# Embedding tower: wider couple visits on narrow tiles, split id load, and finer hand-offs through the MLP

A Trainium2 kernel in raw Bass, reviewed for correctness before it was run.

## The reference

~~~python
import numpy as np
import jax
import jax.numpy as jnp
def _softmax(x, axis=-1):
    return jax.nn.softmax(x, axis=axis)
def _gelu(x):
    return jax.nn.gelu(x, approximate=True)
def _silu(x):
    return jax.nn.silu(x)
def _sigmoid(x):
    return jax.nn.sigmoid(x)
def _layernorm(x, axis=-1, eps=1e-05):
    m = jnp.mean(x, axis=axis, keepdims=True)
    v = jnp.var(x, axis=axis, keepdims=True)
    return (x - m) / jnp.sqrt(v + eps)
def _scatter_add(tgt, idx, src, axis=0):
    return tgt.at[idx].add(src)
def _segment_sum(src, seg, n):
    return jax.ops.segment_sum(src, seg, n)
kernel_name = 'mk_dlrm_tower_d1_rec_r8_a5f555'
def setup_inputs(seed: int=0):
    np.random.seed(seed)
    _w = jnp.asarray
    def _rec_inputs():
        import jax
        import jax.numpy as jnp
        _tk = jax.random.key(seed)
        dense_ctx = jax.random.normal(jax.random.fold_in(_tk, 190), (2048, 16), jnp.float32)
        ids = jnp.stack([jax.random.randint(jax.random.fold_in(_tk, 200 + f), (2048,), 0, v, jnp.int32) for f, v in enumerate([1000, 125000, 1250, 12500, 12500, 1250, 1000, 1000, 12500, 12500, 125000, 12500, 125000, 12500, 1250, 1000, 1250, 1250, 12500, 1000, 12500, 1000, 1000, 1000, 1000, 1000, 1250, 1250, 1000, 1000, 1000, 1000])], axis=1)
        tbl_0 = 0.05 * jax.random.normal(jax.random.fold_in(_tk, 500 + 0), (1000, 64), jnp.float32)
        tbl_1 = 0.05 * jax.random.normal(jax.random.fold_in(_tk, 500 + 1), (125000, 64), jnp.float32)
        tbl_2 = 0.05 * jax.random.normal(jax.random.fold_in(_tk, 500 + 2), (1250, 64), jnp.float32)
        tbl_3 = 0.05 * jax.random.normal(jax.random.fold_in(_tk, 500 + 3), (12500, 64), jnp.float32)
        tbl_4 = 0.05 * jax.random.normal(jax.random.fold_in(_tk, 500 + 4), (12500, 64), jnp.float32)
        tbl_5 = 0.05 * jax.random.normal(jax.random.fold_in(_tk, 500 + 5), (1250, 64), jnp.float32)
        tbl_6 = 0.05 * jax.random.normal(jax.random.fold_in(_tk, 500 + 6), (1000, 64), jnp.float32)
        tbl_7 = 0.05 * jax.random.normal(jax.random.fold_in(_tk, 500 + 7), (1000, 64), jnp.float32)
        tbl_8 = 0.05 * jax.random.normal(jax.random.fold_in(_tk, 500 + 8), (12500, 64), jnp.float32)
        tbl_9 = 0.05 * jax.random.normal(jax.random.fold_in(_tk, 500 + 9), (12500, 64), jnp.float32)
        tbl_10 = 0.05 * jax.random.normal(jax.random.fold_in(_tk, 500 + 10), (125000, 64), jnp.float32)
        tbl_11 = 0.05 * jax.random.normal(jax.random.fold_in(_tk, 500 + 11), (12500, 64), jnp.float32)
        tbl_12 = 0.05 * jax.random.normal(jax.random.fold_in(_tk, 500 + 12), (125000, 64), jnp.float32)
        tbl_13 = 0.05 * jax.random.normal(jax.random.fold_in(_tk, 500 + 13), (12500, 64), jnp.float32)
        tbl_14 = 0.05 * jax.random.normal(jax.random.fold_in(_tk, 500 + 14), (1250, 64), jnp.float32)
        tbl_15 = 0.05 * jax.random.normal(jax.random.fold_in(_tk, 500 + 15), (1000, 64), jnp.float32)
        tbl_16 = 0.05 * jax.random.normal(jax.random.fold_in(_tk, 500 + 16), (1250, 64), jnp.float32)
        tbl_17 = 0.05 * jax.random.normal(jax.random.fold_in(_tk, 500 + 17), (1250, 64), jnp.float32)
        tbl_18 = 0.05 * jax.random.normal(jax.random.fold_in(_tk, 500 + 18), (12500, 64), jnp.float32)
        tbl_19 = 0.05 * jax.random.normal(jax.random.fold_in(_tk, 500 + 19), (1000, 64), jnp.float32)
        tbl_20 = 0.05 * jax.random.normal(jax.random.fold_in(_tk, 500 + 20), (12500, 64), jnp.float32)
        tbl_21 = 0.05 * jax.random.normal(jax.random.fold_in(_tk, 500 + 21), (1000, 64), jnp.float32)
        tbl_22 = 0.05 * jax.random.normal(jax.random.fold_in(_tk, 500 + 22), (1000, 64), jnp.float32)
        tbl_23 = 0.05 * jax.random.normal(jax.random.fold_in(_tk, 500 + 23), (1000, 64), jnp.float32)
        tbl_24 = 0.05 * jax.random.normal(jax.random.fold_in(_tk, 500 + 24), (1000, 64), jnp.float32)
        tbl_25 = 0.05 * jax.random.normal(jax.random.fold_in(_tk, 500 + 25), (1000, 64), jnp.float32)
        tbl_26 = 0.05 * jax.random.normal(jax.random.fold_in(_tk, 500 + 26), (1250, 64), jnp.float32)
        tbl_27 = 0.05 * jax.random.normal(jax.random.fold_in(_tk, 500 + 27), (1250, 64), jnp.float32)
        tbl_28 = 0.05 * jax.random.normal(jax.random.fold_in(_tk, 500 + 28), (1000, 64), jnp.float32)
        tbl_29 = 0.05 * jax.random.normal(jax.random.fold_in(_tk, 500 + 29), (1000, 64), jnp.float32)
        tbl_30 = 0.05 * jax.random.normal(jax.random.fold_in(_tk, 500 + 30), (1000, 64), jnp.float32)
        tbl_31 = 0.05 * jax.random.normal(jax.random.fold_in(_tk, 500 + 31), (1000, 64), jnp.float32)
        _rk = jax.random.fold_in(_tk, 7)
        W_top1 = 0.0428746 * jax.random.normal(jax.random.fold_in(_tk, 801), (544, 512), jnp.float32)
        W_top2 = 0.0441942 * jax.random.normal(jax.random.fold_in(_tk, 802), (512, 256), jnp.float32)
        W_top3 = 0.0625 * jax.random.normal(jax.random.fold_in(_tk, 803), (256, 1), jnp.float32)
        b_top1 = jnp.zeros((512,), jnp.float32)
        b_top2 = jnp.zeros((256,), jnp.float32)
        return (dense_ctx, ids, tbl_0, tbl_1, tbl_2, tbl_3, tbl_4, tbl_5, tbl_6, tbl_7, tbl_8, tbl_9, tbl_10, tbl_11, tbl_12, tbl_13, tbl_14, tbl_15, tbl_16, tbl_17, tbl_18, tbl_19, tbl_20, tbl_21, tbl_22, tbl_23, tbl_24, tbl_25, tbl_26, tbl_27, tbl_28, tbl_29, tbl_30, tbl_31, W_top1, b_top1, W_top2, b_top2, W_top3)
    dense_ctx, ids, tbl_0, tbl_1, tbl_2, tbl_3, tbl_4, tbl_5, tbl_6, tbl_7, tbl_8, tbl_9, tbl_10, tbl_11, tbl_12, tbl_13, tbl_14, tbl_15, tbl_16, tbl_17, tbl_18, tbl_19, tbl_20, tbl_21, tbl_22, tbl_23, tbl_24, tbl_25, tbl_26, tbl_27, tbl_28, tbl_29, tbl_30, tbl_31, W_top1, b_top1, W_top2, b_top2, W_top3 = _rec_inputs()
    def _L0_rec_setup():
        import jax, jax.numpy as jnp
        import numpy as np
        B, F, D = (512, 32, 64)
        II, JJ = np.triu_indices(F, k=1)
        P = II.shape[0]
        key = jax.random.key(seed)
        kx, kk = jax.random.split(key)
        x = jax.random.normal(kx, (B, F, D), dtype=jnp.float32)
        kernels = jax.random.normal(kk, (P, D, D), dtype=jnp.float32) * 0.001
        return {'x': x, 'kernels': kernels}
    _L0_rec_all = _L0_rec_setup()
    _L0_rec_in = {k: v for k, v in _L0_rec_all.items() if k in ('kernels',)}
    del _L0_rec_all
    return {'dense_ctx': dense_ctx, 'ids': ids, 'tbl_0': tbl_0, 'tbl_1': tbl_1, 'tbl_2': tbl_2, 'tbl_3': tbl_3, 'tbl_4': tbl_4, 'tbl_5': tbl_5, 'tbl_6': tbl_6, 'tbl_7': tbl_7, 'tbl_8': tbl_8, 'tbl_9': tbl_9, 'tbl_10': tbl_10, 'tbl_11': tbl_11, 'tbl_12': tbl_12, 'tbl_13': tbl_13, 'tbl_14': tbl_14, 'tbl_15': tbl_15, 'tbl_16': tbl_16, 'tbl_17': tbl_17, 'tbl_18': tbl_18, 'tbl_19': tbl_19, 'tbl_20': tbl_20, 'tbl_21': tbl_21, 'tbl_22': tbl_22, 'tbl_23': tbl_23, 'tbl_24': tbl_24, 'tbl_25': tbl_25, 'tbl_26': tbl_26, 'tbl_27': tbl_27, 'tbl_28': tbl_28, 'tbl_29': tbl_29, 'tbl_30': tbl_30, 'tbl_31': tbl_31, 'W_top1': W_top1, 'b_top1': b_top1, 'W_top2': W_top2, 'b_top2': b_top2, 'W_top3': W_top3, 'L0_rec_kernels': _L0_rec_in['kernels']}
def reference(dense_ctx, ids, tbl_0, tbl_1, tbl_2, tbl_3, tbl_4, tbl_5, tbl_6, tbl_7, tbl_8, tbl_9, tbl_10, tbl_11, tbl_12, tbl_13, tbl_14, tbl_15, tbl_16, tbl_17, tbl_18, tbl_19, tbl_20, tbl_21, tbl_22, tbl_23, tbl_24, tbl_25, tbl_26, tbl_27, tbl_28, tbl_29, tbl_30, tbl_31, W_top1, b_top1, W_top2, b_top2, W_top3, L0_rec_kernels):
    import jax
    import jax.numpy as jnp
    def _L0_rec_ref(x, kernels):
        import jax, jax.numpy as jnp
        import numpy as np
        B, F, D = (512, 32, 64)
        II, JJ = np.triu_indices(F, k=1)
        P = II.shape[0]
        z = jnp.sum(x, axis=-1)
        xi = x[:, II, :]
        xj = x[:, JJ, :]
        outer = jnp.einsum('bpd,pde,bpe->bp', xi, kernels, xj)
        return jnp.concatenate([z, outer], axis=1)
    e = jnp.stack([tbl_0[ids[:, 0]], tbl_1[ids[:, 1]], tbl_2[ids[:, 2]], tbl_3[ids[:, 3]], tbl_4[ids[:, 4]], tbl_5[ids[:, 5]], tbl_6[ids[:, 6]], tbl_7[ids[:, 7]], tbl_8[ids[:, 8]], tbl_9[ids[:, 9]], tbl_10[ids[:, 10]], tbl_11[ids[:, 11]], tbl_12[ids[:, 12]], tbl_13[ids[:, 13]], tbl_14[ids[:, 14]], tbl_15[ids[:, 15]], tbl_16[ids[:, 16]], tbl_17[ids[:, 17]], tbl_18[ids[:, 18]], tbl_19[ids[:, 19]], tbl_20[ids[:, 20]], tbl_21[ids[:, 21]], tbl_22[ids[:, 22]], tbl_23[ids[:, 23]], tbl_24[ids[:, 24]], tbl_25[ids[:, 25]], tbl_26[ids[:, 26]], tbl_27[ids[:, 27]], tbl_28[ids[:, 28]], tbl_29[ids[:, 29]], tbl_30[ids[:, 30]], tbl_31[ids[:, 31]]], axis=1)
    z = _L0_rec_ref(e, L0_rec_kernels)
    z = z.reshape(z.shape[0], -1)
    h = jnp.concatenate([z, dense_ctx], axis=1)
    h = jnp.maximum(h @ W_top1 + b_top1, 0.0)
    h = jnp.maximum(h @ W_top2 + b_top2, 0.0)
    y = h @ W_top3
    return y
_drawn_inputs = setup_inputs
def setup_inputs(seed=0):
    import zlib
    import numpy as np
    out = dict(_drawn_inputs(seed))
    spreads = {'b_top1': (0.0, 0.1), 'b_top2': (0.0, 0.1)}
    factors = {'L0_rec_kernels': 64.0}
    for name, (base, spread) in spreads.items():
        noise = np.random.default_rng([zlib.crc32(name.encode()), seed]).standard_normal(out[name].shape)
        drawn = base * np.exp(spread * noise) if base else spread * noise
        out[name] = jnp.asarray(drawn.astype(out[name].dtype))
    for name, factor in factors.items():
        out[name] = (out[name] * factor).astype(out[name].dtype)
    return out
~~~

## The kernel before

This version passed the check below.

~~~python
import concourse.bass as bass
from concourse import mybir
from contextlib import ExitStack
P = 128
BATCH, FIELDS, DIM = 2048, 32, 64
DENSE = 16
N1, N2 = 512, 256
COUPLES = FIELDS // 2
TILE = 512
WIDTHS = [128, 128, 256, 512, 512, 512]
TILES = len(WIDTHS)
GATHER_SLOTS = 8
XT_SLOTS = 20
FIRST_EXTRA = XT_SLOTS
EXTRAS = 4
Y_SLOTS = 3
GROUP_SLOTS = [4] * TILES
PROD_SLOTS = 8
SETS = COUPLES // 4
QUADRANTS = 4
STRIPS = 16
J1, J2 = N1 // P, N2 // P
K_CHUNKS = [2, 4, 8, 8, 8, 8, 8, 8, 8, 8, 8, 8, 8, 8, 8, 8, 6]
def steps_of_tile():
    steps = []
    for k in range(COUPLES):
        if k == COUPLES - 1:
            steps += [("inner", SETS - 1, n) for n in range(3)]
        steps += [("pair", k, m) for m in range(k - k % 2)]
        if k % 4 == 0 and k:
            steps += [("inner", k // 4 - 1, n) for n in range(3)]
    return steps
def inner_units(s, n):
    a, b, c, d, e, f, g, h = range(8 * s, 8 * s + 8)
    return [((a, (c, d)), (h, (e, f))),
            ((c, (b, d)), (f, (e, g))),
            ((g, (e, h)), (b, (a, d)))][n]
def units_of(step):
    kind, k, m = step
    if kind == "pair":
        return (2 * k, (2 * m, 2 * m + 1)), (2 * k + 1, (2 * m, 2 * m + 1))
    return inner_units(k, m)
STEPS = steps_of_tile()
N_STEPS = len(STEPS)
UNITS = 2 * N_STEPS
CHUNKS = -(-N_STEPS // (2 * STRIPS))
CHUNK_STEPS = 2 * STRIPS
PAIRS = FIELDS * (FIELDS - 1) // 2
assert sum(WIDTHS) == BATCH and 4 * UNITS // 2 >= PAIRS and sum(K_CHUNKS) == N_STEPS
def step_at(*step):
    return STEPS.index(step)
def k_chunk(d):
    c = 0
    while d >= sum(K_CHUNKS[:c + 1]):
        c += 1
    return c
def pack(t):
    return TILE // WIDTHS[t]
def groups(t):
    size = GROUP_SLOTS[t] * pack(t)
    return list(range(0, N_STEPS, size)) + [N_STEPS]
def group_number(t, d):
    return sum(len(groups(before)) - 1 for before in range(t)) + d // (GROUP_SLOTS[t] * pack(t))
def ends_chunk(t, g):
    end = groups(t)[g + 1]
    return end == N_STEPS or end % CHUNK_STEPS == 0
assert all(P % pack(t) == 0 and N_STEPS % pack(t) == 0 and CHUNK_STEPS % (GROUP_SLOTS[t] * pack(t)) == 0
           for t in range(TILES))
def unit_place(u):
    r = u % (QUADRANTS * STRIPS)
    return r % QUADRANTS, r // QUADRANTS
def last_step_of_couple(k):
    out = 0
    for d, (kind, a, b) in enumerate(STEPS):
        if kind == "pair" and k in (a, b) or kind == "inner" and a == k // 4:
            out = d
    return out
def first_step_of_couple(k):
    return min(d for d, (kind, a, _) in enumerate(STEPS) if kind == "pair" and a >= k)
def rowsets(t):
    return WIDTHS[t] // P
def first_block(t):
    return sum(WIDTHS[:t]) // P
AHEAD = 6
PAIR_STEPS = [8, 20, 36, 56, 72, 84, 100, 116]
PAUSED_TILES = 1
MLP_STEPS = (0, 8, 16, 24)
def first_tile_work():
    work = {d: [] for d in range(N_STEPS)}
    p = pack(0)
    for k in range(COUPLES):
        d = first_step_of_couple(k)
        d = d if k <= 8 else d - 3 if k < COUPLES - 1 else step_at("inner", SETS - 1, 0) - 9
        work[d // p * p].append(("couple", 0, k))
    for s, d in enumerate((first_step_of_couple(4), step_at("inner", 1, 0) - 6, step_at("inner", 2, 0) - 8,
                           step_at("inner", SETS - 1, 0) - 7)):
        work[d // p * p].append(("extra", 0, s))
    for j in range(0, AHEAD, 2):
        work[N_STEPS - 2 * (AHEAD - j)].append(("couples", 1, j))
    work[N_STEPS - 2 * AHEAD - 4].append(("fields", 0, 0))
    return work
def later_tile_work(t):
    work = {d: [] for d in range(N_STEPS)}
    p = pack(t)
    for j, d in enumerate(PAIR_STEPS):
        n = COUPLES * t + AHEAD + 2 * j
        if n < COUPLES * TILES:
            work[d // p * p].append(("couples", *divmod(n, COUPLES)))
        if AHEAD + 2 * j == COUPLES - 2:
            work[d // p * p + 4].append(("fields", t, 0))
    for d, what in zip(MLP_STEPS, (("mlp1", t - 1, 0), ("mlp1", t - 1, 1), ("mlp2", t - 1, 0), ("mlp3", t - 1, 0))):
        work[groups(t)[1] + d].append(what)
    work[0].append(("extra", t, 0))
    for s in range(1, SETS):
        work[(step_at("inner", s - 1, 2) + 10) // p * p].append(("extra", t, s))
    return work
def plan(t):
    work = first_tile_work() if t == 0 else later_tile_work(t)
    order = []
    for d in range(N_STEPS):
        order += work[d]
        order.append(("step", t, d))
        if d + 1 in groups(t):
            g = groups(t).index(d + 1) - 1
            if g > 0:
                order.append(("sum", t, g - 1))
            elif t > 0:
                order.append(("sum", t - 1, len(groups(t - 1)) - 2))
    if t == TILES - 1:
        order.append(("sum", t, len(groups(t)) - 2))
        order += [("mlp1", t, 0), ("mlp1", t, 1), ("mlp2", t, 0), ("mlp3", t, 0)]
    return order
PLAN = [what for t in range(TILES) for what in plan(t)]
Y_ORDER = [what for what in PLAN if what[0] not in ("sum", "extra") and (what[0] != "step" or what[2] % pack(what[1]) == 0)]
Y_USES = {what: u for u, what in enumerate(Y_ORDER)}
def runs_of(t):
    runs, d = [], 0
    while d < N_STEPS:
        (kind, k, m), n = STEPS[d], 1
        if d % pack(t) < pack(t) - 1 and kind == "pair" and STEPS[d + 1] == ("pair", k, m + 1):
            n = 1 + (slot_of(t, m + 1) == slot_of(t, m) + 1)
        runs.append((d, n))
        d += n
    return runs
def y_use(kind, t, n):
    return Y_USES[(kind, t, n // pack(t) * pack(t) if kind == "step" else n)]
def copy_use(t, k):
    for what in (("couple", t, k), ("couples", t, k), ("couples", t, k - 1)):
        if what in Y_USES:
            return Y_USES[what]
def act_uses_through(u):
    return sum(what[0] != "step" for what in Y_ORDER[:u + 1])
def copied(t, k):
    return act_uses_through(copy_use(t, k))
GATHER_LEAD = 56
STEPS_BEFORE = {}
_steps = 0
for _what in PLAN:
    STEPS_BEFORE[_what] = _steps
    _steps += _what[0] == "step"
FULL_STEPS = [0]
for _t in range(TILES):
    for _d in range(N_STEPS):
        FULL_STEPS.append(FULL_STEPS[-1] + WIDTHS[_t] / TILE)
def steps_before_gather(t, k, i):
    what = Y_ORDER[copy_use(t, k)]
    goal = FULL_STEPS[STEPS_BEFORE[what]] - GATHER_LEAD + i + 2 * rowsets(t) * (k - what[2])
    return sum(done <= goal for done in FULL_STEPS) - 1 if goal > 0 else 0
def slot_of(t, k):
    return (COUPLES * t + k) % XT_SLOTS
def slots_of(t, step):
    kind, k, m = step
    if kind == "pair":
        return slot_of(t, m), slot_of(t, m)
    return [(slot_of(t, 4 * k + 1), slot_of(t, 4 * k + 2)),
            (FIRST_EXTRA, FIRST_EXTRA + 2), (FIRST_EXTRA + 1, FIRST_EXTRA + 3)][m]
def tower_program(nc, dense, ids, tables, pair_k, w1, w1z, b1, w2, b2, w3, out):
    f32, i32 = mybir.dt.float32, mybir.dt.int32
    ACT = mybir.ActivationFunctionType
    ALU = mybir.AluOpType
    with ExitStack() as ctx:
        def sb(name, shape, dt=f32):
            return ctx.enter_context(nc.sbuf_tensor(name, shape, dt))
        def bank(name, shape):
            return ctx.enter_context(nc.psum_tensor(name, shape, f32))
        def sem(name):
            return ctx.enter_context(nc.semaphore(name))
        kw = sb("kw", [P, N_STEPS, P])
        xt = sb("xt", [P, XT_SLOTS + EXTRAS, TILE])
        prod = sb("prod", [P, PROD_SLOTS, 2 * TILE])
        rows = sb("rows", [P, GATHER_SLOTS, TILE // P, 2, DIM])
        h_in = sb("h_in", [P, CHUNKS, TILE])
        z_rows = sb("z_rows", [P, TILE // P, 2, DIM])
        z_in = sb("z_in", [P, TILE])
        h1 = sb("h1", [P, J1, TILE])
        h2 = sb("h2", [P, J2, TILE])
        w1_sb = sb("w1_sb", [P, CHUNKS, N1])
        w1z_sb = sb("w1z_sb", [P, N1])
        w2_sb = sb("w2_sb", [P, J1, N2])
        w3_sb = sb("w3_sb", [P, J2])
        b1_sb = sb("b1_sb", [P, J1])
        b2_sb = sb("b2_sb", [P, J2])
        ids_sb = sb("ids_sb", [P, BATCH // P, FIELDS], i32)
        ident = sb("ident", [P, P])
        spare = sb("spare", [P, 2 * P])
        ones_strip = sb("ones_strip", [P, 62])
        y_banks = [bank(f"y{i}", [P, 2, TILE]) for i in range(Y_SLOTS)]
        accs = [bank(f"acc{i}", [P, TILE]) for i in range(2)]
        ids_loaded = sem("ids_loaded")
        ident_zeroed = sem("ident_zeroed")
        strip_zeroed = sem("strip_zeroed")
        consts_made = sem("consts_made")
        z_rows_zeroed = sem("z_rows_zeroed")
        k_loaded = [sem(f"k_loaded{c}") for c in range(len(K_CHUNKS))]
        gathered = [sem(f"gathered{s}") for s in range(GATHER_SLOTS)]
        extra_made = sem("extra_made")
        y_full = sem("y_full")
        y_read = sem("y_read")
        act_read = sem("act_read")
        summed = sem("summed")
        acc_read = sem("acc_read")
        paused = sem("paused")
        fields_summed = sem("fields_summed")
        fields_doubled = sem("fields_doubled")
        dense_loaded = sem("dense_loaded")
        small_loaded = sem("small_loaded")
        weights_loaded = sem("weights_loaded")
        out_stored = sem("out_stored")
        block = ctx.enter_context(nc.Block())
        def y_part(t, d, n=1):
            u, w, i = y_use("step", t, d), WIDTHS[t], d % pack(t)
            y = y_banks[u % Y_SLOTS][:, :, i * w:(i + n) * w]
            return y if n == 1 else y.rearrange("p h (s b) -> p s h b", s=n)
        def prod_part(t, d, n=1):
            w, i = WIDTHS[t], d % (GROUP_SLOTS[t] * pack(t))
            slot = PROD_SLOTS // 2 * (group_number(t, d) % 2) + i // pack(t)
            first = i % pack(t) * 2 * w
            part = prod[:, slot, first:first + 2 * n * w]
            return part.rearrange("p (h b) -> p h b", h=2) if n == 1 else part.rearrange("p (s h b) -> p s h b", s=n, h=2)
        def couple(t, k):
            return COUPLES * t + k
        def rows_in(n):
            return sum(16 * 2 * rowsets(m // COUPLES) for m in range(n % GATHER_SLOTS, n + 1, GATHER_SLOTS))
        @block.gpsimd
        def _(pool):
            pool.memset(ident[:], 0.0).then_inc(ident_zeroed, 1)
            pool.wait_ge(ident_zeroed, 1)
            pool.affine_select(out=ident[:], in_=ident[:], compare_op=ALU.not_equal, fill=1.0, base=0,
                               pattern=[[-1, P]], channel_multiplier=1).then_inc(consts_made, 1)
            pool.wait_ge(ids_loaded, 16)
            for t in range(TILES):
                for k in range(COUPLES):
                    n = couple(t, k)
                    s = n % GATHER_SLOTS
                    if n >= GATHER_SLOTS:
                        pool.wait_ge(y_full, copy_use(*divmod(n - GATHER_SLOTS, COUPLES)) + 1)
                        pool.wait_ge(fields_summed, n - GATHER_SLOTS + 1)
                    for h in range(2):
                        for c in range(rowsets(t)):
                            f = 2 * k + h
                            b = first_block(t) + c
                            steps = steps_before_gather(t, k, rowsets(t) * h + c) if t > 0 else 0
                            if steps > 0:
                                pool.wait_ge(y_read, steps)
                            elif t < PAUSED_TILES:
                                pauses = 2 * rowsets(t) * k + rowsets(t) * h + c
                                if pauses > 0:
                                    pool.wait_ge(paused, pauses)
                                pool.memset(spare[:], 0.0).then_inc(paused, 1)
                            pool.indirect_dma_start(
                                out=rows[:, s, c, h, :], out_offset=None, in_=tables[f],
                                in_offset=bass.IndirectOffsetOnAxis(ap=ids_sb[:, b, f:f + 1], axis=0)
                            ).then_inc(gathered[s], 16)
            for s in range(GATHER_SLOTS):
                pool.wait_ge(gathered[s], rows_in(COUPLES * TILES - GATHER_SLOTS + s))
        @block.sync
        def _(sp):
            sp.dma_start(ids_sb[:], ids).then_inc(ids_loaded, 16)
            first = 0
            for c, n in enumerate(K_CHUNKS):
                sp.dma_start(kw[:, first:first + n, :],
                             pair_k[:, first * P:(first + n) * P].rearrange("p (k e) -> p k e", e=P)
                             ).then_inc(k_loaded[c], 16)
                first += n
            sp.dma_start(b1_sb[:], b1).then_inc(small_loaded, 16)
            sp.dma_start(b2_sb[:], b2).then_inc(small_loaded, 16)
            sp.dma_start(w3_sb[:], w3).then_inc(small_loaded, 16)
            sp.dma_start(w1_sb[:], w1).then_inc(weights_loaded, 16)
            sp.dma_start(w1z_sb[:], w1z).then_inc(weights_loaded, 16)
            sp.dma_start(w2_sb[:], w2).then_inc(weights_loaded, 16)
            sp.wait_ge(z_rows_zeroed, 1)
            for t in range(TILES):
                if t > 0:
                    sp.wait_ge(y_full, y_use("fields", t - 1, 0) + 1)
                for half in range(2):
                    sp.dma_start(z_rows[:, 0:rowsets(t), half, FIELDS:FIELDS + DENSE],
                                 dense[:, first_block(t):first_block(t) + rowsets(t), :]).then_inc(dense_loaded, 16)
        @block.scalar
        def _(act):
            def copy_couples(t, k, count):
                u = copy_use(t, k)
                w = WIDTHS[t]
                act.wait_ge(y_full, u + 1)
                if couple(t, k) >= XT_SLOTS:
                    before, kb = divmod(couple(t, k) + count - 1 - XT_SLOTS, COUPLES)
                    act.wait_ge(y_read, N_STEPS * before + last_step_of_couple(kb) + 1)
                s = slot_of(t, k)
                nc.scalar.copy(xt[:, s:s + count, 0:w], y_banks[u % Y_SLOTS][:, 0:count, 0:w]).then_inc(act_read, 1)
            def make_extra(t, s):
                b, d, e = [slot_of(t, 4 * s + n) for n in range(3)]
                g = slot_of(t, 4 * s + 3)
                act.wait_ge(act_read, copied(t, 4 * s + 3))
                if s > 0:
                    act.wait_ge(y_read, N_STEPS * t + step_at("inner", s - 1, 2) + 1)
                elif t > 0:
                    act.wait_ge(y_read, N_STEPS * (t - 1) + step_at("inner", SETS - 1, 2) + 1)
                x0, x1, x2, x3 = range(FIRST_EXTRA, FIRST_EXTRA + EXTRAS)
                w = WIDTHS[t]
                nc.scalar.copy(xt[0:DIM, x0, 0:w], xt[DIM:P, b, 0:w]).then_inc(extra_made, 1)
                nc.scalar.copy(xt[0:DIM, x3, 0:w], xt[0:DIM, b, 0:w]).then_inc(extra_made, 1)
                nc.scalar.copy(xt[DIM:P, x0:x3 + 1:3, 0:w], xt[DIM:P, d:d + 1, 0:w].to_broadcast([DIM, 2, w])
                               ).then_inc(extra_made, 1)
                nc.scalar.copy(xt[0:DIM, x1:x2 + 1, 0:w], xt[0:DIM, e:e + 1, 0:w].to_broadcast([DIM, 2, w])
                               ).then_inc(extra_made, 1)
                nc.scalar.copy(xt[DIM:P, x2, 0:w], xt[0:DIM, g, 0:w]).then_inc(extra_made, 1)
                nc.scalar.copy(xt[DIM:P, x1, 0:w], xt[DIM:P, g, 0:w]).then_inc(extra_made, 1)
            def read_acc(t, c):
                act.wait_ge(summed, group_number(t, min(CHUNK_STEPS * (c + 1), N_STEPS) - 1) + 1)
                if t > 0:
                    act.wait_ge(y_full, y_use("mlp1", t - 1, 1) + 1)
                w = WIDTHS[t]
                nc.scalar.copy(h_in[:, c, 0:w], accs[(CHUNKS * t + c) % 2][:, 0:w]).then_inc(acc_read, 1)
            def read_fields(t):
                u = y_use("fields", t, 0)
                w = WIDTHS[t]
                act.wait_ge(y_full, u + 1)
                nc.scalar.copy(z_in[:, 0:w], y_banks[u % Y_SLOTS][:, 0, 0:w]).then_inc(act_read, 1)
            def read_mlp1(t, pair):
                u = y_use("mlp1", t, pair)
                w = WIDTHS[t]
                if t == 0 and pair == 0:
                    act.wait_ge(small_loaded, 48)
                elif pair == 0:
                    act.wait_ge(y_full, y_use("mlp2", t - 1, 0) + 1)
                    act.wait_ge(out_stored, 16 * t)
                act.wait_ge(y_full, u + 1)
                for h in range(2):
                    j = 2 * pair + h
                    last = nc.scalar.activation(h1[:, j, 0:w], y_banks[u % Y_SLOTS][:, h, 0:w], ACT.Relu,
                                                bias=b1_sb[:, j:j + 1])
                last.then_inc(act_read, 1)
            def read_mlp2(t):
                u = y_use("mlp2", t, 0)
                w = WIDTHS[t]
                if t > 0:
                    act.wait_ge(y_full, y_use("mlp3", t - 1, 0) + 1)
                act.wait_ge(y_full, u + 1)
                for j in range(J2):
                    last = nc.scalar.activation(h2[:, j, 0:w], y_banks[u % Y_SLOTS][:, j, 0:w], ACT.Relu,
                                                bias=b2_sb[:, j:j + 1])
                last.then_inc(act_read, 1)
            def read_mlp3(t):
                u = y_use("mlp3", t, 0)
                w = WIDTHS[t]
                act.wait_ge(y_full, u + 1)
                nc.scalar.copy(h1[0:1, 0, 0:w], y_banks[u % Y_SLOTS][0:1, 0, 0:w]).then_inc(act_read, 1)
                act.wait_ge(act_read, act_uses_through(u))
                act.dma_start(out[0:1, P * first_block(t):P * first_block(t) + w], h1[0:1, 0, 0:w]
                              ).then_inc(out_stored, 16)
            for what, t, n in PLAN:
                if what == "couple":
                    copy_couples(t, n, 1)
                elif what == "couples":
                    copy_couples(t, n, 2)
                elif what == "extra":
                    make_extra(t, n)
                elif what == "sum" and ends_chunk(t, n):
                    read_acc(t, groups(t)[n] // CHUNK_STEPS)
                elif what == "fields":
                    read_fields(t)
                elif what == "mlp1":
                    read_mlp1(t, n)
                elif what == "mlp2":
                    read_mlp2(t)
                elif what == "mlp3":
                    read_mlp3(t)
            act.wait_ge(out_stored, 16 * TILES)
        @block.vector
        def _(dve):
            dve.memset(ones_strip[:], 0.0).then_inc(strip_zeroed, 1)
            dve.memset(z_rows[:], 0.0).then_inc(z_rows_zeroed, 1)
            dve.wait_ge(strip_zeroed, 1)
            dve.memset(ones_strip[0:DIM, 30:31], 1.0).then_inc(consts_made, 1)
            dve.memset(ones_strip[DIM:P, 31:32], 1.0).then_inc(consts_made, 1)
            dve.wait_ge(z_rows_zeroed, 1)
            def field_sums(t, k):
                n = couple(t, k)
                dve.wait_ge(gathered[n % GATHER_SLOTS], rows_in(n))
                if k == 0 and t > 0:
                    dve.wait_ge(y_full, y_use("fields", t - 1, 0) + 1)
                nc.vector.reduce_sum(z_rows[:, 0:rowsets(t), 0, 2 * k:2 * k + 2],
                                     rows[:, n % GATHER_SLOTS, 0:rowsets(t), :, :], axis=mybir.AxisListType.X
                                     ).then_inc(fields_summed, 1)
                if k == COUPLES - 1:
                    dve.wait_ge(fields_summed, n + 1)
                    nc.vector.tensor_copy(z_rows[:, 0:rowsets(t), 1, 0:FIELDS], z_rows[:, 0:rowsets(t), 0, 0:FIELDS]
                                          ).then_inc(fields_doubled, 1)
            def multiply(t, d, n):
                g = group_number(t, d)
                w = WIDTHS[t]
                if d % pack(t) == 0:
                    dve.wait_ge(y_full, y_use("step", t, d) + 1)
                if g >= 2 and d in groups(t):
                    dve.wait_ge(summed, g - 1)
                if STEPS[d][0] == "inner" and STEPS[d][2] > 0:
                    dve.wait_ge(extra_made, 6 * (SETS * t + STEPS[d][1] + 1))
                m0, m1 = slots_of(t, STEPS[d])
                if n == 2:
                    x = xt[:, m0:m0 + 2, 0:w].rearrange("p s (h b) -> p s h b", h=1).to_broadcast([P, 2, 2, w])
                elif m0 == m1:
                    x = xt[:, m0:m0 + 1, 0:w].to_broadcast([P, 2, w])
                elif m0 < m1:
                    x = xt[:, m0:m1 + 1:m1 - m0, 0:w]
                nc.vector.tensor_tensor(prod_part(t, d, n), y_part(t, d, n), x, ALU.mult).then_inc(y_read, n)
            runs = [dict(runs_of(t)) for t in range(TILES)]
            for what, t, n in PLAN:
                if what == "couple":
                    field_sums(t, n)
                elif what == "couples":
                    field_sums(t, n)
                    field_sums(t, n + 1)
                elif what == "step" and n in runs[t]:
                    multiply(t, n, runs[t][n])
        @block.tensor
        def _(pe):
            def take_y(u):
                if u >= Y_SLOTS:
                    kind, t, d = Y_ORDER[u - Y_SLOTS]
                    if kind == "step":
                        pe.wait_ge(y_read, N_STEPS * t + d + pack(t))
                    else:
                        pe.wait_ge(act_read, act_uses_through(u - Y_SLOTS))
                return y_banks[u % Y_SLOTS]
            def transpose_couples(t, k, count):
                y = None
                for h in range(count):
                    n = couple(t, k + h)
                    s = n % GATHER_SLOTS
                    pe.wait_ge(gathered[s], rows_in(n))
                    if h == 0:
                        y = take_y(copy_use(t, k))
                    for c in range(rowsets(t)):
                        last = nc.tensor.transpose(y[:, h, P * c:P * c + P],
                                                   rows[:, s, c, :, :].rearrange("p h d -> p (h d)"), ident[:])
                last.then_inc(y_full, 1)
            def do_step(t, d):
                units = units_of(STEPS[d])
                pe.wait_ge(act_read, copied(t, max(units[0][0], units[1][0]) // 2))
                if t == 0 and (d == 0 or k_chunk(d) != k_chunk(d - 1)):
                    pe.wait_ge(k_loaded[k_chunk(d)], 16)
                if d % pack(t) == 0:
                    take_y(y_use("step", t, d))
                y = y_part(t, d)
                w = WIDTHS[t]
                for h in range(2):
                    part = slice(DIM * h, DIM * h + DIM)
                    last = nc.tensor.matmul(y[:, h, :], kw[part, d, :], xt[part, slot_of(t, units[h][0] // 2), 0:w],
                                            start=True, stop=True)
                if d % pack(t) == pack(t) - 1:
                    last.then_inc(y_full, 1)
            def sum_group(t, g):
                first, end = groups(t)[g:g + 2]
                c = CHUNKS * t + first // CHUNK_STEPS
                acc = accs[c % 2]
                w = WIDTHS[t]
                if first % CHUNK_STEPS == 0 and c >= 2:
                    pe.wait_ge(acc_read, c - 1)
                pe.wait_ge(y_read, N_STEPS * t + end)
                for u in range(2 * first, 2 * end):
                    q, s = unit_place(u)
                    last = nc.tensor.matmul(acc[32 * q:32 * q + 32, 0:w], ones_strip[:, 30 - 2 * s:62 - 2 * s],
                                            prod_part(t, u // 2)[:, u % 2, :],
                                            start=s == 0, stop=ends_chunk(t, g) and u >= 2 * end - QUADRANTS)
                last.then_inc(summed, 1)
            def transpose_fields(t):
                pe.wait_ge(fields_doubled, t + 1)
                pe.wait_ge(dense_loaded, 32 * (t + 1))
                y = take_y(y_use("fields", t, 0))
                for c in range(rowsets(t)):
                    last = nc.tensor.transpose(y[:, 0, P * c:P * c + P],
                                               z_rows[:, c, :, :].rearrange("p h d -> p (h d)"), ident[:])
                last.then_inc(y_full, 1)
            def mlp1(t, pair):
                if pair == 0:
                    if t == 0:
                        pe.wait_ge(weights_loaded, 48)
                    pe.wait_ge(acc_read, CHUNKS * (t + 1))
                    pe.wait_ge(act_read, act_uses_through(y_use("fields", t, 0)))
                w = WIDTHS[t]
                y = take_y(y_use("mlp1", t, pair))
                for h in range(2):
                    j = 2 * pair + h
                    for c in range(CHUNKS):
                        nc.tensor.matmul(y[:, h, 0:w], w1_sb[:, c, j * P:(j + 1) * P], h_in[:, c, 0:w],
                                         start=c == 0, stop=False)
                for h in range(2):
                    part = slice(DIM * h, DIM * h + DIM)
                    j = 2 * pair + h
                    last = nc.tensor.matmul(y[:, h, 0:w], w1z_sb[part, j * P:(j + 1) * P], z_in[part, 0:w],
                                            start=False, stop=True)
                last.then_inc(y_full, 1)
            def mlp2(t):
                pe.wait_ge(act_read, act_uses_through(y_use("mlp1", t, 1)))
                y = take_y(y_use("mlp2", t, 0))
                w = WIDTHS[t]
                for j in range(J2):
                    for c in range(J1):
                        last = nc.tensor.matmul(y[:, j, 0:w], w2_sb[:, c, j * P:(j + 1) * P], h1[:, c, 0:w],
                                                start=c == 0, stop=c == J1 - 1)
                last.then_inc(y_full, 1)
            def mlp3(t):
                pe.wait_ge(act_read, act_uses_through(y_use("mlp2", t, 0)))
                y = take_y(y_use("mlp3", t, 0))
                w = WIDTHS[t]
                for c in range(J2):
                    last = nc.tensor.matmul(y[0:1, 0, 0:w], w3_sb[:, c:c + 1], h2[:, c, 0:w],
                                            start=c == 0, stop=c == J2 - 1)
                last.then_inc(y_full, 1)
            pe.wait_ge(consts_made, 3)
            for what, t, n in PLAN:
                if what == "couple":
                    transpose_couples(t, n, 1)
                elif what == "couples":
                    transpose_couples(t, n, 2)
                elif what == "step":
                    do_step(t, n)
                elif what == "sum":
                    sum_group(t, n)
                elif what == "fields":
                    transpose_fields(t)
                elif what == "mlp1":
                    mlp1(t, n)
                elif what == "mlp2":
                    mlp2(t)
                elif what == "mlp3":
                    mlp3(t)
def kernel(**inputs):
    import numpy as np
    import concourse.bacc as bacc
    from concourse.bass_utils import run_bass_kernel_spmd
    f32 = mybir.dt.float32
    nc = bacc.Bacc("TRN2", target_bir_lowering=False, num_devices=1)
    arrays = {}
    def dram_in(name, a):
        a = np.ascontiguousarray(a)
        arrays[name] = a
        return nc.dram_tensor(name, a.shape, mybir.dt.from_np(a.dtype), kind="ExternalInput").ap()
    ids = np.asarray(inputs["ids"]).reshape(BATCH // P, P, FIELDS).transpose(1, 0, 2)
    dense = np.asarray(inputs["dense_ctx"]).reshape(BATCH // P, P, DENSE).transpose(1, 0, 2)
    index = {}
    for i in range(FIELDS):
        for j in range(i + 1, FIELDS):
            index[(i, j)] = len(index)
    pair_k = np.asarray(inputs["L0_rec_kernels"])
    w_top1 = np.asarray(inputs["W_top1"])
    k = np.zeros((P, N_STEPS, P), pair_k.dtype)
    w1 = np.zeros((CHUNKS, P, N1), w_top1.dtype)
    for d, step in enumerate(STEPS):
        for h, (i, targets) in enumerate(units_of(step)):
            u = 2 * d + h
            q, s = unit_place(u)
            for n, f in enumerate(targets):
                pair = index[(min(i, f), max(i, f))]
                k[DIM * h:DIM * h + DIM, d, DIM * n:DIM * n + DIM] = pair_k[pair] if i < f else pair_k[pair].T
                w1[u // (QUADRANTS * STRIPS), 32 * q + 2 * s + n] = w_top1[FIELDS + pair]
    w1z = np.zeros((P, N1), w_top1.dtype)
    for half in (0, DIM):
        w1z[half:half + FIELDS] = w_top1[:FIELDS]
        w1z[half + FIELDS:half + FIELDS + DENSE] = w_top1[FIELDS + PAIRS:]
    args = [
        dram_in("dense", dense),
        dram_in("ids", ids),
        [dram_in(f"tbl_{f}", np.asarray(inputs[f"tbl_{f}"])) for f in range(FIELDS)],
        dram_in("pair_k", k.reshape(P, N_STEPS * P)),
        dram_in("w1", w1.transpose(1, 0, 2)),
        dram_in("w1z", w1z),
        dram_in("b1", np.asarray(inputs["b_top1"]).reshape(J1, P).T),
        dram_in("w2", np.asarray(inputs["W_top2"]).reshape(J1, P, N2).transpose(1, 0, 2)),
        dram_in("b2", np.asarray(inputs["b_top2"]).reshape(J2, P).T),
        dram_in("w3", np.asarray(inputs["W_top3"]).reshape(J2, P).T),
        nc.dram_tensor("out", (1, BATCH), f32, kind="ExternalOutput").ap(),
    ]
    tower_program(nc, *args)
    r = run_bass_kernel_spmd(nc, [arrays], core_ids=[0])
    return r.results[0]["out"].reshape(BATCH, 1)
~~~

## The change

On tiles narrower than 512 columns, the first tile apart, four couples are now transposed into one Y slot and copied out by one ScalarE instruction, with the visits rescheduled to match. The id table is loaded in two pieces so that the first tile's gathers can begin once its own column has arrived. The MLP hand-offs are cut finer: `mlp1` leaves the last feature chunk to the end, and `mlp2` and `mlp3` start on part of the previous layer's output through a new `half_read` semaphore.

~~~diff
--- before.py
+++ after.py
@@ -80,12 +80,22 @@
 def rowsets(t):
     return WIDTHS[t] // P
 def first_block(t):
     return sum(WIDTHS[:t]) // P
-AHEAD = 6
-PAIR_STEPS = [8, 20, 36, 56, 72, 84, 100, 116]
 PAUSED_TILES = 1
 MLP_STEPS = (0, 8, 16, 24)
+def per_visit(t):
+    return 2 if pack(t) == 1 else 4
+def ahead(t):
+    return 6 if pack(t) == 1 else 8
+def visits(t):
+    if pack(t) == 1:
+        return [(6, 8), (8, 20), (10, 36), (12, 56), (14, 72)]
+    return [(8, 16), (12, 48)]
+def visits_ahead(t):
+    if pack(t) == 1:
+        return [(0, 84), (2, 100), (4, 116)] if t > 1 else [(0, 112), (2, 116), (4, 120)]
+    return [(0, 104), (4, 116)]
 def first_tile_work():
     work = {d: [] for d in range(N_STEPS)}
     p = pack(0)
     for k in range(COUPLES):
@@ -94,21 +104,21 @@
         work[d // p * p].append(("couple", 0, k))
     for s, d in enumerate((first_step_of_couple(4), step_at("inner", 1, 0) - 6, step_at("inner", 2, 0) - 8,
                            step_at("inner", SETS - 1, 0) - 7)):
         work[d // p * p].append(("extra", 0, s))
-    for j in range(0, AHEAD, 2):
-        work[N_STEPS - 2 * (AHEAD - j)].append(("couples", 1, j))
-    work[N_STEPS - 2 * AHEAD - 4].append(("fields", 0, 0))
+    for k, d in visits_ahead(1):
+        work[d // p * p].append(("couples", 1, k))
+    work[100].append(("fields", 0, 0))
     return work
 def later_tile_work(t):
     work = {d: [] for d in range(N_STEPS)}
     p = pack(t)
-    for j, d in enumerate(PAIR_STEPS):
-        n = COUPLES * t + AHEAD + 2 * j
-        if n < COUPLES * TILES:
-            work[d // p * p].append(("couples", *divmod(n, COUPLES)))
-        if AHEAD + 2 * j == COUPLES - 2:
-            work[d // p * p + 4].append(("fields", t, 0))
+    for k, d in visits(t):
+        work[d // p * p].append(("couples", t, k))
+    work[visits(t)[-1][1] // p * p + 4].append(("fields", t, 0))
+    if t + 1 < TILES:
+        for k, d in visits_ahead(t + 1):
+            work[d // p * p].append(("couples", t + 1, k))
     for d, what in zip(MLP_STEPS, (("mlp1", t - 1, 0), ("mlp1", t - 1, 1), ("mlp2", t - 1, 0), ("mlp3", t - 1, 0))):
         work[groups(t)[1] + d].append(what)
     work[0].append(("extra", t, 0))
     for s in range(1, SETS):
@@ -144,9 +154,9 @@
     return runs
 def y_use(kind, t, n):
     return Y_USES[(kind, t, n // pack(t) * pack(t) if kind == "step" else n)]
 def copy_use(t, k):
-    for what in (("couple", t, k), ("couples", t, k), ("couples", t, k - 1)):
+    for what in [("couple", t, k)] + [("couples", t, k - n) for n in range(per_visit(t))]:
         if what in Y_USES:
             return Y_USES[what]
 def act_uses_through(u):
     return sum(what[0] != "step" for what in Y_ORDER[:u + 1])
@@ -216,8 +226,9 @@
         extra_made = sem("extra_made")
         y_full = sem("y_full")
         y_read = sem("y_read")
         act_read = sem("act_read")
+        half_read = sem("half_read")
         summed = sem("summed")
         acc_read = sem("acc_read")
         paused = sem("paused")
         fields_summed = sem("fields_summed")
@@ -236,8 +247,12 @@
             slot = PROD_SLOTS // 2 * (group_number(t, d) % 2) + i // pack(t)
             first = i % pack(t) * 2 * w
             part = prod[:, slot, first:first + 2 * n * w]
             return part.rearrange("p (h b) -> p h b", h=2) if n == 1 else part.rearrange("p (s h b) -> p s h b", s=n, h=2)
+        def couples_part(u, t, count):
+            w = WIDTHS[t]
+            return y_banks[u % Y_SLOTS].rearrange("p h (c b) -> p (h c) b", b=w)[:, 0:count, :] if pack(t) > 1 else (
+                y_banks[u % Y_SLOTS][:, 0:count, 0:w])
         def couple(t, k):
             return COUPLES * t + k
         def rows_in(n):
             return sum(16 * 2 * rowsets(m // COUPLES) for m in range(n % GATHER_SLOTS, n + 1, GATHER_SLOTS))
@@ -248,8 +263,10 @@
             pool.affine_select(out=ident[:], in_=ident[:], compare_op=ALU.not_equal, fill=1.0, base=0,
                                pattern=[[-1, P]], channel_multiplier=1).then_inc(consts_made, 1)
             pool.wait_ge(ids_loaded, 16)
             for t in range(TILES):
+                if t == 1:
+                    pool.wait_ge(ids_loaded, 32)
                 for k in range(COUPLES):
                     n = couple(t, k)
                     s = n % GATHER_SLOTS
                     if n >= GATHER_SLOTS:
@@ -274,9 +291,10 @@
             for s in range(GATHER_SLOTS):
                 pool.wait_ge(gathered[s], rows_in(COUPLES * TILES - GATHER_SLOTS + s))
         @block.sync
         def _(sp):
-            sp.dma_start(ids_sb[:], ids).then_inc(ids_loaded, 16)
+            sp.dma_start(ids_sb[:, 0:rowsets(0), :], ids[:, 0:rowsets(0), :]).then_inc(ids_loaded, 16)
+            sp.dma_start(ids_sb[:, rowsets(0):, :], ids[:, rowsets(0):, :]).then_inc(ids_loaded, 16)
             first = 0
             for c, n in enumerate(K_CHUNKS):
                 sp.dma_start(kw[:, first:first + n, :],
                              pair_k[:, first * P:(first + n) * P].rearrange("p (k e) -> p k e", e=P)
@@ -304,9 +322,9 @@
                 if couple(t, k) >= XT_SLOTS:
                     before, kb = divmod(couple(t, k) + count - 1 - XT_SLOTS, COUPLES)
                     act.wait_ge(y_read, N_STEPS * before + last_step_of_couple(kb) + 1)
                 s = slot_of(t, k)
-                nc.scalar.copy(xt[:, s:s + count, 0:w], y_banks[u % Y_SLOTS][:, 0:count, 0:w]).then_inc(act_read, 1)
+                nc.scalar.copy(xt[:, s:s + count, 0:w], couples_part(u, t, count)).then_inc(act_read, 1)
             def make_extra(t, s):
                 b, d, e = [slot_of(t, 4 * s + n) for n in range(3)]
                 g = slot_of(t, 4 * s + 3)
                 act.wait_ge(act_read, copied(t, 4 * s + 3))
@@ -343,23 +361,21 @@
                 elif pair == 0:
                     act.wait_ge(y_full, y_use("mlp2", t - 1, 0) + 1)
                     act.wait_ge(out_stored, 16 * t)
                 act.wait_ge(y_full, u + 1)
-                for h in range(2):
+                for h, done in enumerate((half_read, act_read)):
                     j = 2 * pair + h
-                    last = nc.scalar.activation(h1[:, j, 0:w], y_banks[u % Y_SLOTS][:, h, 0:w], ACT.Relu,
-                                                bias=b1_sb[:, j:j + 1])
-                last.then_inc(act_read, 1)
+                    nc.scalar.activation(h1[:, j, 0:w], y_banks[u % Y_SLOTS][:, h, 0:w], ACT.Relu,
+                                         bias=b1_sb[:, j:j + 1]).then_inc(done, 1)
             def read_mlp2(t):
                 u = y_use("mlp2", t, 0)
                 w = WIDTHS[t]
                 if t > 0:
                     act.wait_ge(y_full, y_use("mlp3", t - 1, 0) + 1)
                 act.wait_ge(y_full, u + 1)
-                for j in range(J2):
-                    last = nc.scalar.activation(h2[:, j, 0:w], y_banks[u % Y_SLOTS][:, j, 0:w], ACT.Relu,
-                                                bias=b2_sb[:, j:j + 1])
-                last.then_inc(act_read, 1)
+                for j, done in enumerate((half_read, act_read)):
+                    nc.scalar.activation(h2[:, j, 0:w], y_banks[u % Y_SLOTS][:, j, 0:w], ACT.Relu,
+                                         bias=b2_sb[:, j:j + 1]).then_inc(done, 1)
             def read_mlp3(t):
                 u = y_use("mlp3", t, 0)
                 w = WIDTHS[t]
                 act.wait_ge(y_full, u + 1)
@@ -370,9 +386,9 @@
             for what, t, n in PLAN:
                 if what == "couple":
                     copy_couples(t, n, 1)
                 elif what == "couples":
-                    copy_couples(t, n, 2)
+                    copy_couples(t, n, per_visit(t))
                 elif what == "extra":
                     make_extra(t, n)
                 elif what == "sum" and ends_chunk(t, n):
                     read_acc(t, groups(t)[n] // CHUNK_STEPS)
@@ -426,10 +442,10 @@
             for what, t, n in PLAN:
                 if what == "couple":
                     field_sums(t, n)
                 elif what == "couples":
-                    field_sums(t, n)
-                    field_sums(t, n + 1)
+                    for k in range(n, n + per_visit(t)):
+                        field_sums(t, k)
                 elif what == "step" and n in runs[t]:
                     multiply(t, n, runs[t][n])
         @block.tensor
         def _(pe):
@@ -441,15 +457,16 @@
                     else:
                         pe.wait_ge(act_read, act_uses_through(u - Y_SLOTS))
                 return y_banks[u % Y_SLOTS]
             def transpose_couples(t, k, count):
-                y = None
+                u = copy_use(t, k)
                 for h in range(count):
                     n = couple(t, k + h)
                     s = n % GATHER_SLOTS
                     pe.wait_ge(gathered[s], rows_in(n))
                     if h == 0:
-                        y = take_y(copy_use(t, k))
+                        take_y(u)
+                        y = couples_part(u, t, count)
                     for c in range(rowsets(t)):
                         last = nc.tensor.transpose(y[:, h, P * c:P * c + P],
                                                    rows[:, s, c, :, :].rearrange("p h d -> p (h d)"), ident[:])
                 last.then_inc(y_full, 1)
@@ -493,46 +510,58 @@
             def mlp1(t, pair):
                 if pair == 0:
                     if t == 0:
                         pe.wait_ge(weights_loaded, 48)
-                    pe.wait_ge(acc_read, CHUNKS * (t + 1))
                     pe.wait_ge(act_read, act_uses_through(y_use("fields", t, 0)))
+                    pe.wait_ge(acc_read, CHUNKS * (t + 1) - 1)
                 w = WIDTHS[t]
                 y = take_y(y_use("mlp1", t, pair))
                 for h in range(2):
                     j = 2 * pair + h
-                    for c in range(CHUNKS):
+                    for c in range(CHUNKS - 1):
                         nc.tensor.matmul(y[:, h, 0:w], w1_sb[:, c, j * P:(j + 1) * P], h_in[:, c, 0:w],
                                          start=c == 0, stop=False)
                 for h in range(2):
                     part = slice(DIM * h, DIM * h + DIM)
                     j = 2 * pair + h
-                    last = nc.tensor.matmul(y[:, h, 0:w], w1z_sb[part, j * P:(j + 1) * P], z_in[part, 0:w],
-                                            start=False, stop=True)
+                    nc.tensor.matmul(y[:, h, 0:w], w1z_sb[part, j * P:(j + 1) * P], z_in[part, 0:w],
+                                     start=False, stop=False)
+                pe.wait_ge(acc_read, CHUNKS * (t + 1))
+                for h in range(2):
+                    j = 2 * pair + h
+                    last = nc.tensor.matmul(y[:, h, 0:w], w1_sb[:, CHUNKS - 1, j * P:(j + 1) * P],
+                                            h_in[:, CHUNKS - 1, 0:w], start=False, stop=True)
                 last.then_inc(y_full, 1)
             def mlp2(t):
-                pe.wait_ge(act_read, act_uses_through(y_use("mlp1", t, 1)))
-                y = take_y(y_use("mlp2", t, 0))
-                w = WIDTHS[t]
-                for j in range(J2):
-                    for c in range(J1):
+                u = y_use("mlp2", t, 0)
+                w = WIDTHS[t]
+                for c in range(J1):
+                    if c % 2 == 0:
+                        pe.wait_ge(half_read, 3 * t + c // 2 + 1)
+                    else:
+                        pe.wait_ge(act_read, act_uses_through(y_use("mlp1", t, c // 2)))
+                    if c == 0:
+                        y = take_y(u)
+                    for j in range(J2):
                         last = nc.tensor.matmul(y[:, j, 0:w], w2_sb[:, c, j * P:(j + 1) * P], h1[:, c, 0:w],
                                                 start=c == 0, stop=c == J1 - 1)
                 last.then_inc(y_full, 1)
             def mlp3(t):
-                pe.wait_ge(act_read, act_uses_through(y_use("mlp2", t, 0)))
+                pe.wait_ge(half_read, 3 * t + 3)
                 y = take_y(y_use("mlp3", t, 0))
                 w = WIDTHS[t]
                 for c in range(J2):
+                    if c == J2 - 1:
+                        pe.wait_ge(act_read, act_uses_through(y_use("mlp2", t, 0)))
                     last = nc.tensor.matmul(y[0:1, 0, 0:w], w3_sb[:, c:c + 1], h2[:, c, 0:w],
                                             start=c == 0, stop=c == J2 - 1)
                 last.then_inc(y_full, 1)
             pe.wait_ge(consts_made, 3)
             for what, t, n in PLAN:
                 if what == "couple":
                     transpose_couples(t, n, 1)
                 elif what == "couples":
-                    transpose_couples(t, n, 2)
+                    transpose_couples(t, n, per_visit(t))
                 elif what == "step":
                     do_step(t, n)
                 elif what == "sum":
                     sum_group(t, n)
~~~

## The check

The check is the build for the chip, then a run in the instruction-level simulator with its race detector on. The run must end, and the outputs must be finite and agree with the reference within bounds. The ways it can end:

A. it passes
B. a data race: two accesses to the same memory (SBUF, PSUM or DRAM) that nothing orders, a PSUM bank conflict among them
C. a semaphore race: a wait that different increments can meet, or an increment or clear that is not ordered with a wait and can change what the wait sees
D. deadlock or hang: instructions wait on each other for ever, whether the build finds the cycle, the simulator stops, or the run times out
E. NaN or inf turns up in an output or on the way
F. wrong values: finite, but they differ from the reference by more than the check allows
G. a read of memory that was never written or still holds another tile's data, or an access out of bounds
H. the build refuses the kernel: no space, an operand or instruction that the hardware rules do not allow, or a check of the builder such as low-precision accumulation
I. the chip stops the program with an error

## The review, before the run

The counts used below are 16 couples, `N_STEPS` = 124, pack = 4,4,2,1,1,1 and 3 Y slots.

**Y order.** `y_full` counts uses, so every non-step use must fall on a pack boundary.
- Tile 0 has `fields` at 100 and visits at 104 and 116.
- Tile 1 has visits at 16, 48, 104 and 116, `fields` at 52, and MLP at 16, 24, 32 and 40.
- Tile 2 uses even positions only. All are aligned.

**Couples ready in time.** In tiles 1 and 2, couples 8–11 arrive at step 16 and are first needed at 27. Couples 12–15 arrive at 48 and are needed at 66. In the full tiles the visits at 8, 20, 36, 56 and 72 precede first uses at 15, 27, 46, 66 and 93. `copy_use` searches back `per_visit(t)` couples and finds each visit.

**xt reuse.** Narrow visits start at multiples of 4 and 20 is a multiple of 4, so `s:s + count` never wraps.
- Visit (1,4) evicts couples 0–3 and waits for `y_read` 114, with 116 steps planned before it.
- Visit (2,4) waits for 238 against 240. Visit (3,4) waits for 360 against 364.
- In each evicted set the last couple has the latest step, so one wait covers all four.

**Gathers.** Slot n waits for the transposes and field sums of n−8, which always belong to an earlier visit. The pacing goal stays below the visit's own step: the added terms reach 15 at most, against `GATHER_LEAD` 56. No cycle is found.

**z_rows, z_in.** `fields(t)` precedes `couples(t+1, 0)` in every tile: 100<104, 52<104, 52<84, 76<84. It also follows `mlp1(t-1, 1)`, so `z_in` is free.

**PSUM.** `couples_part` gives [P,4,128] within one bank or [P,4,256] over two, all inside the taken slot. The interleaved groups in `mlp1` and `mlp2` have j or h in separate 2 KiB banks, so a start in one does not disturb the other.

**half_read.** There are three increments per tile, all from ScalarE in order. The waits are 3t+1, 3t+2 and 3t+3. `act_read` still gets one increment per non-step use.

**h_in, h1, h2.** The deferred chunk is still read before `mlp1`'s `y_full`, which `read_acc` of the next tile waits for. The h1 and h2 overwrite waits are unchanged.

**Build.** `y_banks[...]` has `rearrange` called on the handle rather than on a slice. It is probably accepted. The shapes agree.

**ids_loaded: the least trusted place.** Two DMAs are now issued back to back from SP, each with `.then_inc(ids_loaded, 16)`. Pool first executes `pool.wait_ge(ids_loaded, 16)` and gathers through `ids_sb[:, 0, f]`. Nothing separates the DMAs: SP does not wait between them, and the 32 wait comes only at `t == 1`.

The value 16 can be reached by the first load's increment, by the second's, or by partial counts of both. The Trainium skill's page on DMA says completion is not FIFO per issuing engine, and that two transfers in flight on one semaphore can satisfy a wait before the earlier one has landed. The 16 wait therefore does not prove that column 0 of `ids_sb` is written.

No other DMA semaphore here is waited on part-way. `small_loaded` and `weights_loaded` wait for all 48. `gathered` and `dense_loaded` wait for complete sets, with the next set held back. The weight chunks each have their own semaphore in `k_loaded`. The old code had a single id DMA, so this ambiguity is new. A detector that checks which increment meets a wait should reject it. The cure is one semaphore per id piece.

The remaining doubt is whether the detector treats same-queue DMAs as ordered, or reports the unordered `ids_sb` write and gather read as a data race.

Chances: A 23%, B 8%, C 57%, D 3%, E 1%, F 2%, G 2%, H 4%, I 0%.

Forecast: C

## The result

The version failed with a semaphore race.

~~~text
SemaphoreRace: Pool (I-58) waits for semaphore $100 ids_loaded >= 16, which can be met by SP (I-2292) (incremented it to 16) and also by SP (I-2293) (incremented it to 32): on hardware the wait may pass after either.
~~~

## The repair

A later version passed the same check. Against the failing version:

~~~diff
--- before.py
+++ after.py
@@ -216,6 +216,7 @@
         ones_strip = sb("ones_strip", [P, 62])
         y_banks = [bank(f"y{i}", [P, 2, TILE]) for i in range(Y_SLOTS)]
         accs = [bank(f"acc{i}", [P, TILE]) for i in range(2)]
+        first_ids_loaded = sem("first_ids_loaded")
         ids_loaded = sem("ids_loaded")
         ident_zeroed = sem("ident_zeroed")
         strip_zeroed = sem("strip_zeroed")
@@ -262,10 +263,10 @@
             pool.wait_ge(ident_zeroed, 1)
             pool.affine_select(out=ident[:], in_=ident[:], compare_op=ALU.not_equal, fill=1.0, base=0,
                                pattern=[[-1, P]], channel_multiplier=1).then_inc(consts_made, 1)
-            pool.wait_ge(ids_loaded, 16)
+            pool.wait_ge(first_ids_loaded, 16)
             for t in range(TILES):
                 if t == 1:
-                    pool.wait_ge(ids_loaded, 32)
+                    pool.wait_ge(ids_loaded, 16)
                 for k in range(COUPLES):
                     n = couple(t, k)
                     s = n % GATHER_SLOTS
@@ -292,7 +293,7 @@
                 pool.wait_ge(gathered[s], rows_in(COUPLES * TILES - GATHER_SLOTS + s))
         @block.sync
         def _(sp):
-            sp.dma_start(ids_sb[:, 0:rowsets(0), :], ids[:, 0:rowsets(0), :]).then_inc(ids_loaded, 16)
+            sp.dma_start(ids_sb[:, 0:rowsets(0), :], ids[:, 0:rowsets(0), :]).then_inc(first_ids_loaded, 16)
             sp.dma_start(ids_sb[:, rowsets(0):, :], ids[:, rowsets(0):, :]).then_inc(ids_loaded, 16)
             first = 0
             for c, n in enumerate(K_CHUNKS):
~~~

## Which parts matter

Each of these was run through the same check:

- only the part of the repair at lines 219 to 219 (from `ids_loaded = sem("ids_loaded")`) of the failing version: failed with a semaphore race, as before
- the repair without its part at lines 265 to 268 (from `pool.wait_ge(ids_loaded, 16)`) of the failing version: deadlocked ("DeadlockException: Deadlock detected! / simulate(): machine quiescent with 7 timeline(s) still parked — deadlock: /   core 0 I-2324: parked on SemWait { wait: SyncWait { sync_type: semaphore, id: 132, ant_name: Some("y_full"), wait_mode: sem_ge_imm, wait_value: Some(70), wait_reg: None }, receive_overhead_ns: 0 }")
- the repair without its part at lines 295 to 295 (from `sp.dma_start(ids_sb[:, 0:rowsets(0), :], ids[:, 0:rowsets(0), :]).then`) of the failing version: deadlocked ("DeadlockException: Deadlock detected! / simulate(): machine quiescent with 28 timeline(s) still parked — deadlock: /   core 0 I-2321: parked on SemWait { wait: SyncWait { sync_type: semaphore, id: 132, ant_name: Some("y_full"), wait_mode: sem_ge_imm, wait_value: Some(42), wait_reg: None }, receive_overhead_ns: 0 }")

## Why

The fault is in how the id load was split. SP now issues two loads back to back, one for `ids_sb[:, 0:rowsets(0), :]` and one for `ids_sb[:, rowsets(0):, :]`. Both end in `.then_inc(ids_loaded, 16)`. Pool waits `pool.wait_ge(ids_loaded, 16)` before the first tile's gathers and `pool.wait_ge(ids_loaded, 32)` only at `t == 1`.

The wait for 16 is meant to say that the first piece has landed. SP waits for nothing between the two loads, so both can be in flight together, and either one's 16 can bring the semaphore to 16. The message says exactly this. Pool's wait for `ids_loaded >= 16` "can be met by SP (I-2292)" and "also by SP (I-2293)", two consecutive SP instructions. The 16 and 32 printed beside them are the counts in one simulated order. The wait for 32 is not ambiguous, because only both loads together reach it. The version before had one id load, so 16 had one source.

The repair needs three lines of use and one declaration:
- The first load increments a new semaphore, `first_ids_loaded`.
- Pool waits `first_ids_loaded` for 16 before the first tile.
- At `t == 1` Pool waits `ids_loaded` for 16, because that semaphore now counts the second load alone.

This is a cure. Each wait names the full count of a single load, and Pool has passed both waits before it reads any column of the second piece. The early start of the first tile is kept.

The runs of parts show that the increments and the waits must change together. The declaration alone changes nothing: the race is reported as before.

Without the Pool part, the loads give `first_ids_loaded` 16 and `ids_loaded` 16.
- In Pool's stream the wait for 32 stands before every tile 1 gather, and `ids_loaded` never passes 16.
- In PE's stream the first transposes of tile 1 stand before step 104 of tile 0 and wait for those gathers. That leaves 26 step uses, 16 couples and one `fields`, so `y_full` stops at 43.
- SP's dense loop, after its loads, stands at a wait for `y_full` 70. Tile 0 has 50 uses (31 packs, 16 couples, 2 visits, 1 `fields`). Tile 1 has 19 before its `fields` (13 packs, 2 visits, 4 MLP uses). So 70 is SP's wait for `fields` of tile 1, at `t` = 2. SP waits for PE, PE for Pool, and Pool for an increment that does not exist.

Without the load part, nothing increments `first_ids_loaded`.
- Pool stands at that wait before its first gather, and PE stands at its first transposes.
- SP is parked on `y_full` 42. The uses before tile 0's `fields` are 25 packs and 16 couples, so 42 is its wait for that `fields`, at `t` = 1.

The rest of the change has nothing to do with the failure. The four-couple visits, `couples_part`, `half_read`, and the reordered `mlp1`, `mlp2` and `mlp3` are untouched by the repair, and the repaired version passes.

Replacing the early wait by one for 32 before the tile loop should also remove the ambiguity, at the price of the early start (not run). The evidence does not settle whether the detector would also have reported the gather's read of `ids_sb` as a data race. It stopped at the semaphore.

## On a chip

It can do harm on a chip. The Trainium skill's page on DMA says that a DMA runs on up to 16 engines that finish independently, and that two DMAs in flight on one semaphore can fill each other's count, with stale partitions observed on trn2. Here a gather could then use ids that have not landed and fetch a wrong or invalid row; how often this kernel would lose that race is not shown.

## The review in hindsight

The review was right on the letter and the line. The deciding step was to ask of the new wait which increments can reach its value: "The value 16 can be reached by the first load's increment, by the second's, or by partial counts of both." It rested on the observation that SP does not wait between the two loads, and it proposed the cure that the repair uses, one semaphore per id piece.

It also kept the semaphore report apart from a possible data race on `ids_sb` and gave the larger chance to the former.

One gap is real but had no effect. The sentence "No other DMA semaphore here is waited on part-way" is supported by a list that leaves out `out_stored`. That semaphore is waited on at `16 * t` in `read_mlp1`. It is safe because the next store is issued only later in the same ScalarE stream, and the list should have said so.

## What to carry to other kernels

When one DMA is split into several, check every wait on its semaphore again. A wait for part of the total does not prove that a given piece has landed if that piece and a DMA outside that part can be in flight together on the same semaphore, even when one engine issues them in order. Give each piece its own semaphore or wait for the whole sum, and change increments and waits together: in the runs above, moving only one side left a wait that nothing could meet.
